# Causal masking of the first key block in key-major attention moved from a score-side matmul to a GpSimd select on the probabilities

A Trainium2 kernel in raw Bass, reviewed for correctness before it was run.

## The reference

~~~python
import numpy as np
import jax
import jax.numpy as jnp
def _softmax(x, axis=-1):
    return jax.nn.softmax(x, axis=axis)
def _gelu(x):
    return jax.nn.gelu(x, approximate=True)
def _silu(x):
    return jax.nn.silu(x)
def _sigmoid(x):
    return jax.nn.sigmoid(x)
def _layernorm(x, axis=-1, eps=1e-05):
    m = jnp.mean(x, axis=axis, keepdims=True)
    v = jnp.var(x, axis=axis, keepdims=True)
    return (x - m) / jnp.sqrt(v + eps)
def _scatter_add(tgt, idx, src, axis=0):
    return tgt.at[idx].add(src)
def _segment_sum(src, seg, n):
    return jax.ops.segment_sum(src, seg, n)
kernel_name = 'mk_vit_tower_d1_tok_img1024_r4_cdf952'
def setup_inputs(seed: int=0):
    np.random.seed(seed)
    _w = jnp.asarray
    def _rec_inputs():
        import jax
        import jax.numpy as jnp
        _rk = jax.random.key(seed)
        x = jax.random.uniform(jax.random.fold_in(_rk, 1), (16, 3, 256, 256), jnp.float32, 0.0, 1)
        return x
    x = _rec_inputs()
    def _L0_tok_setup():
        import jax, jax.numpy as jnp
        import numpy as np
        _GRAY_W = (0.2989, 0.587, 0.114)
        key = jax.random.key(seed)
        x = jax.random.uniform(key, (32, 3, 256, 256), dtype=jnp.float32)
        sx = jnp.array([[-3.0, 0.0, 3.0], [-10.0, 0.0, 10.0], [-3.0, 0.0, 3.0]], dtype=jnp.float32)
        scharr = jnp.stack([sx, sx.T])[:, None, :, :]
        return {'x': x, 'scharr': scharr}
    _L0_tok_all = _L0_tok_setup()
    _L0_tok_in = {k: v for k, v in _L0_tok_all.items() if k in ('scharr',)}
    del _L0_tok_all
    def _L0_attn_setup():
        import math
        import jax, jax.numpy as jnp
        import numpy as np
        D_MODEL = 256
        N_HEADS = 16
        D_K = D_MODEL // N_HEADS
        D_C = 64
        B, S = (2, 512)
        key = jax.random.key(seed)
        ks = jax.random.split(key, 7)
        sd = lambda fan_in: 1.0 / math.sqrt(fan_in)
        return {'x': jax.random.normal(ks[0], (B, S, D_MODEL), dtype=jnp.float32), 'W_dq': jax.random.uniform(ks[1], (D_MODEL, D_C), minval=-sd(D_MODEL), maxval=sd(D_MODEL), dtype=jnp.float32), 'W_uq': jax.random.uniform(ks[2], (D_C, N_HEADS * D_K), minval=-sd(D_C), maxval=sd(D_C), dtype=jnp.float32), 'W_dkv': jax.random.uniform(ks[3], (D_MODEL, D_C), minval=-sd(D_MODEL), maxval=sd(D_MODEL), dtype=jnp.float32), 'W_uk': jax.random.uniform(ks[4], (D_C, N_HEADS * D_K), minval=-sd(D_C), maxval=sd(D_C), dtype=jnp.float32), 'W_uv': jax.random.uniform(ks[5], (D_C, N_HEADS * D_K), minval=-sd(D_C), maxval=sd(D_C), dtype=jnp.float32), 'W_o': jax.random.uniform(ks[6], (N_HEADS * D_K, D_MODEL), minval=-sd(N_HEADS * D_K), maxval=sd(N_HEADS * D_K), dtype=jnp.float32)}
    _L0_attn_all = _L0_attn_setup()
    _L0_attn_in = {k: v for k, v in _L0_attn_all.items() if k in ('W_dq', 'W_uq', 'W_dkv', 'W_uk', 'W_uv', 'W_o')}
    del _L0_attn_all
    def _L0_ffn_setup():
        import jax, jax.numpy as jnp
        import numpy as np
        key = jax.random.key(seed)
        kx, kw = jax.random.split(key)
        x = jax.random.normal(kx, (32, 1024, 256), dtype=jnp.float32)
        weight = jax.random.normal(kw, (256, 256), dtype=jnp.float32) * 0.01
        return {'x': x, 'weight': weight}
    _L0_ffn_all = _L0_ffn_setup()
    _L0_ffn_in = {k: v for k, v in _L0_ffn_all.items() if k in ('weight',)}
    del _L0_ffn_all
    return {'x': x, 'L0_tok_scharr': _L0_tok_in['scharr'], 'L0_attn_W_dq': _L0_attn_in['W_dq'], 'L0_attn_W_uq': _L0_attn_in['W_uq'], 'L0_attn_W_dkv': _L0_attn_in['W_dkv'], 'L0_attn_W_uk': _L0_attn_in['W_uk'], 'L0_attn_W_uv': _L0_attn_in['W_uv'], 'L0_attn_W_o': _L0_attn_in['W_o'], 'L0_ffn_weight': _L0_ffn_in['weight']}
def reference(x, L0_tok_scharr, L0_attn_W_dq, L0_attn_W_uq, L0_attn_W_dkv, L0_attn_W_uk, L0_attn_W_uv, L0_attn_W_o, L0_ffn_weight):
    import jax
    import jax.numpy as jnp
    def _L0_tok_ref(x, scharr):
        import jax, jax.numpy as jnp
        import numpy as np
        _GRAY_W = (0.2989, 0.587, 0.114)
        w = jnp.asarray(_GRAY_W, dtype=x.dtype)
        gray = jnp.einsum('bchw,c->bhw', x, w)[:, None]
        edges = jax.lax.conv_general_dilated(gray, scharr, window_strides=(1, 1), padding='SAME', dimension_numbers=('NCHW', 'OIHW', 'NCHW'))
        abs_edges = jnp.sqrt(jnp.square(edges))
        edge = abs_edges.sum(axis=1) / 2
        return edge
    def _L0_attn_ref(x, W_dq, W_uq, W_dkv, W_uk, W_uv, W_o):
        import math
        import jax, jax.numpy as jnp
        import numpy as np
        D_MODEL = 256
        N_HEADS = 16
        D_K = D_MODEL // N_HEADS
        D_C = 64
        B, S = (2, 512)
        Bx, Sx, _ = x.shape
        c_q = x @ W_dq
        Q = (c_q @ W_uq).reshape(Bx, Sx, N_HEADS, D_K)
        c_kv = x @ W_dkv
        K = (c_kv @ W_uk).reshape(Bx, Sx, N_HEADS, D_K)
        V = (c_kv @ W_uv).reshape(Bx, Sx, N_HEADS, D_K)
        scores = jnp.einsum('bqhd,bkhd->bhqk', Q, K) / math.sqrt(D_K)
        causal = jnp.tril(jnp.ones((Sx, Sx), dtype=bool))
        scores = jnp.where(causal, scores, -jnp.inf)
        attn = jax.nn.softmax(scores, axis=-1)
        out = jnp.einsum('bhqk,bkhd->bqhd', attn, V).reshape(Bx, Sx, N_HEADS * D_K)
        return out @ W_o
    def _L0_ffn_ref(x, weight):
        import jax, jax.numpy as jnp
        import numpy as np
        b_weight = jnp.sign(weight)
        return jnp.einsum('bsi,oi->bso', x, b_weight)
    h = _L0_tok_ref(x, L0_tok_scharr)
    h = h + _L0_attn_ref(_layernorm(h, axis=-1), L0_attn_W_dq, L0_attn_W_uq, L0_attn_W_dkv, L0_attn_W_uk, L0_attn_W_uv, L0_attn_W_o)
    h = h + _L0_ffn_ref(_layernorm(h, axis=-1), L0_ffn_weight)
    return h
_drawn_inputs = setup_inputs
def setup_inputs(seed=0):
    import zlib
    import numpy as np
    out = dict(_drawn_inputs(seed))
    spreads = {}
    factors = {'L0_attn_W_dq': 8.0, 'L0_attn_W_uq': 8.0, 'L0_attn_W_uk': 8.0}
    for name, (base, spread) in spreads.items():
        noise = np.random.default_rng([zlib.crc32(name.encode()), seed]).standard_normal(out[name].shape)
        drawn = base * np.exp(spread * noise) if base else spread * noise
        out[name] = jnp.asarray(drawn.astype(out[name].dtype))
    for name, factor in factors.items():
        out[name] = (out[name] * factor).astype(out[name].dtype)
    return out
~~~

## The kernel before

This version passed the check below.

Parts that the change does not touch are left out, as marked.

~~~python
import concourse.bass as bass
from concourse import mybir
from contextlib import ExitStack
F32 = mybir.dt.float32
BF16 = mybir.dt.bfloat16
ALU = mybir.AluOpType
ACT = mybir.ActivationFunctionType
AX = mybir.AxisListType
P = 128
IMAGES = 16
CH = 3
S = 256
D = 256
T = S // P
DC = 64
H = 16
DK = D // H
GRAY = (0.2989, 0.587, 0.114)
EPS = 1e-5
TAPS = 3
FILTERS = 2
RB = 32
NB = S // RB
RI = RB + TAPS - 1
KC = TAPS * RI
FOOT = TAPS * RB
ROW_LOADS = TAPS + RI - RB
W2 = D + 2
PARTS = 3
SLOTS = 2 * PARTS
SLOTS_OF_PART = (slice(0, 5, 4), slice(1, 6, 4), slice(2, 4))
PRODUCTS = 6
FROM_Q = ((0, 0), (1, 0), (0, 2))
FROM_K = ((4, 1), (4, 1), (3, 1))
OPERAND_LOADS = len(FROM_Q) + len(FROM_K)
KQ = PRODUCTS * DK
KM = KQ + PARTS
G = 4
NG = H // G
HALF = H // T
VW = 32
NQ = S // VW
MASK = -3.0e38
SCALE = DK ** -0.5
FIRST = -4
LAST = IMAGES + 2
H_RING = 5
V_RING = 4
ST_RING = 3
ON_VECTOR = 2
BY_SCALAR = 5
def live(n):
    return 0 <= n < IMAGES
def upto(n):
    return min(max(n + 1, 0), IMAGES)
def head_of(g, i):
    return (g // 2) * HALF + g % 2 + 2 * i
def need(engine, semaphore, count):
    if count > 0:
        engine.wait_ge(semaphore, count)
def build(nc, x, scharr, w_dq, w_uq, w_dkv, w_uk, w_uv, w_o, w_ffn, out):
    gray_dram = nc.dram_tensor("gray_padded", [IMAGES, S + 2, W2], F32, kind="Internal").ap()
    parts_dram = nc.dram_tensor("qk_parts", [IMAGES, SLOTS, T, P, S], BF16, kind="Internal").ap()
    with ExitStack() as ctx:
        def sb(name, shape, dt=F32):
            return ctx.enter_context(nc.sbuf_tensor(name, shape, dt))
        def sem(name):
            return ctx.enter_context(nc.semaphore(name))
        ident = sb("ident", [P, P])
        ident_bf = sb("ident_bf", [P, P], BF16)
        mask_qk = sb("mask_qk", [P, G, P], BF16)
        mask_kq = sb("mask_kq", [P, 2, P], BF16)
        ones = sb("ones", [PARTS * HALF, 2 * S], BF16)
        cap_kq = sb("cap_kq", [P, P])
        band = sb("band", [P, FILTERS, RB])
        w_c = sb("w_c", [P, T, 2 * DC])
        w_qk = sb("w_qk", [P, T, DK, HALF])
        w_v = sb("w_v", [P, D])
        w_out = sb("w_out", [P, T, D])
        w_sign = sb("w_sign", [P, T, D])
        power = sb("power", [P, T])
        taps = sb("taps", [P, FILTERS, TAPS])
        taps_row = sb("taps_row", [FOOT, FILTERS, TAPS, TAPS])
        diag = sb("diag", [P, TAPS, RB])
        zeros = sb("zeros", [IMAGES, W2])
        first = sb("first", [P, 1])
        raw_qk = sb("raw_qk", [P, D])
        raw_w = sb("raw_w", [P, T, D])
        above = sb("above", [P, T, D])
        signs = sb("signs", [P, T, D])
        x_sb = sb("x_sb", [P, 2, CH, T, D])
        gray = sb("gray", [P, 2, T, W2])
        rows = sb("rows", [P, 2, NB, D])
        edge = sb("edge", [P, T, FILTERS, D])
        h_ring = sb("h_ring", [P, H_RING, T, D])
# ... lines 96 to 112 left out
        top_rows = sb("top_rows", [PARTS * HALF, S], BF16)
        probs = sb("probs", [P, NG, G, S + P])
        u = sb("u", [P, T, 2, NQ, VW])
        recip = sb("recip", [P, T, 2, NQ])
# ... lines 117 to 128 left out
        bank = ctx.enter_context(nc.psum_tensor("bank", [P, 8, 512], F32))
# ... lines 130 to 132 left out
        ps_lo = bank[:, 2, :].rearrange("p (h s) -> p h s", s=P)
        ps_k0 = bank[:, 3:5, :].rearrange("p b (h s) -> p (b h) s", s=S)
        ps_k1 = bank[:, 5, :].rearrange("p (h s) -> p h s", s=P)
        ps_mt = bank[:, 5, :]
# ... lines 137 to 154 left out
        weights_in = sem("weights_in")
        cleared = sem("cleared")
        out_in = sem("out_in")
        zeroed = sem("zeroed")
        edges_out = sem("edges_out")
        warmed = sem("warmed")
        drawn = sem("drawn")
        bordered = sem("bordered")
        band_step = sem("band_step")
# ... lines 164 to 193 left out
        xt_done = sem("xt_done")
        xt_copied = sem("xt_copied")
        c_done = sem("c_done")
        c_copied = sem("c_copied")
        qk_done = sem("qk_done")
        v_done = sem("v_done")
        v_copied = sem("v_copied")
        part0_done = sem("part0_done")
        rest_done = sem("rest_done")
        key_part1_done = sem("key_part1_done")
        part1_done = sem("part1_done")
        part2_done = sem("part2_done")
        key_part2_done = sem("key_part2_done")
        hi_done = sem("hi_done")
        lo_done = sem("lo_done")
        max_hi_done = sem("max_hi_done")
        max_lo_done = sem("max_lo_done")
        cut = [sem(f"cut{i}") for i in range(4)]
        mt_done = sem("mt_done")
        mt_copied = sem("mt_copied")
        k0_done = sem("k0_done")
        k1_done = sem("k1_done")
        capped = sem("capped")
        exp0_done = sem("exp0_done")
        exp1_done = sem("exp1_done")
        o_done = sem("o_done")
        o_turned = sem("o_turned")
        recip_done = sem("recip_done")
        attn_done = sem("attn_done")
        at_done = sem("at_done")
        proj_done = sem("proj_done")
        top_proj_done = sem("top_proj_done")
        top_ffn_done = sem("top_ffn_done")
        top_z_done = sem("top_z_done")
        top_y_done = sem("top_y_done")
        y_done = sem("y_done")
        stats2_done = sem("stats2_done")
        mv2_done = sem("mv2_done")
        var2_done = sem("var2_done")
        less2_done = sem("less2_done")
        rstd2_done = sem("rstd2_done")
        shift2_done = sem("shift2_done")
        yn_done = sem("yn_done")
        yt_done = sem("yt_done")
        yt_copied = sem("yt_copied")
        ffn_done = sem("ffn_done")
        z_done = sem("z_done")
        block = ctx.enter_context(nc.Block())
        @block.sync
        def _(sp):
# ... lines 244 to 254 left out
            def load_rows(n):
# ... lines 256 to 258 left out
                if n < 2:
                    sp.wait_ge(edges_out, 32)
                for dx in range(TAPS):
                    sp.dma_start(rows[dx * RB:(dx + 1) * RB, n % 2, :, :],
                                 bass.AP(gray_dram.tensor, image + dx, [[W2, RB], [RB * W2, NB], [1, D]])
                                 ).then_inc(rows_in[n % 2], 16)
                for r in range(RI - RB):
                    sp.dma_start(rows[FOOT + r * TAPS:FOOT + (r + 1) * TAPS, n % 2, :, :],
                                 bass.AP(gray_dram.tensor, image + (RB + r) * W2,
                                         [[1, TAPS], [RB * W2, NB], [1, D]])
                                 ).then_inc(rows_in[n % 2], 16)
            def store_slots(n, slots, done):
# ... lines 271 to 279 left out
            def load_operands(n, hf):
                slot = T * P * S
                sp.wait_ge(parts_out[n % 2], 2 * 16 * (n // 2 + 1))
                need(sp, k1_done, NG * (n - ST_RING + 1))
                for j in range(len(FROM_Q)):
                    if j == 2:
                        sp.wait_ge(third_out[n % 2], 16 * (n // 2 + 1))
                    for st, (first, stride) in ((q_st, FROM_Q[j]), (k_st, FROM_K[j])):
                        sp.dma_start(st[j * 2 * DK:(j + 1) * 2 * DK, n % ST_RING, hf, :, :],
                                     bass.AP(parts_dram.tensor, (n * SLOTS + first) * slot + hf * P * S,
                                             [[HALF * S, DK], [stride * slot, 2], [1, HALF * S]])
                                     ).then_inc(st_in[n % ST_RING][hf], 16)
# ... lines 292 to 300 left out
            def load_taps():
                sp.dma_start(taps_row[:, :, :, :].rearrange("p f y x -> p (f y x)"),
                             bass.AP(scharr.tensor, scharr.offset, [[0, FOOT], [1, FILTERS * TAPS * TAPS]])
                             ).then_inc(taps_in, 16)
                for r in range(RI - RB):
                    sp.dma_start(taps[FOOT + r * TAPS:FOOT + (r + 1) * TAPS, :, :].unsqueeze(3),
                                 bass.AP(scharr.tensor, scharr.offset,
                                         [[1, TAPS], [TAPS * TAPS, FILTERS], [TAPS, TAPS], [1, 1]]),
                                 allow_slow_non_contiguous=True).then_inc(taps_in, 16)
            def load_outputs():
                sp.dma_start(raw_w[:, :, :], w_ffn.rearrange("(t p) i -> p t i", p=P)).then_inc(ffn_in, 16)
# ... lines 312 to 358 left out
                    store_z(i - 3)
                if live(i + 4):
                    load_rows(i + 4)
            sp.wait_ge(z_out[0], 16 * IMAGES // 2)
            sp.wait_ge(z_out[1], 16 * (IMAGES // 2 + 1))
        @block.gpsimd
        def _(pool):
            def draw_diagonals():
                for dx in range(TAPS):
                    if dx:
                        pool.wait_ge(drawn, dx)
                    part = diag[dx * RB:(dx + 1) * RB]
                    pool.affine_select(out=part, in_=part, compare_op=ALU.not_equal, fill=1.0,
                                       base=0, pattern=[[-1, TAPS], [-1, RB]],
                                       channel_multiplier=1).then_inc(drawn, 1)
                for dx in range(TAPS):
                    pool.wait_ge(drawn, TAPS + dx)
                    foot = diag[FOOT:P]
                    pool.affine_select(out=foot, in_=foot, compare_op=ALU.not_equal, fill=1.0,
                                       base=TAPS * RB - dx, pattern=[[-TAPS, TAPS], [-TAPS, RB]],
                                       channel_multiplier=1).then_inc(drawn, 1)
                pool.wait_ge(drawn, 2 * TAPS)
            def draw_masks():
                pool.wait_ge(cleared, 7)
                for m in (ident, ident_bf):
                    pool.affine_select(out=m[:, :], in_=m[:, :], compare_op=ALU.not_equal, fill=1.0, base=0,
                                       pattern=[[-1, P]], channel_multiplier=1).then_inc(drawn, 1)
                pool.affine_select(out=mask_qk[:, :, :], in_=mask_qk[:, :, :], compare_op=ALU.is_ge, fill=MASK,
                                   base=0, pattern=[[0, G], [-1, P]], channel_multiplier=1).then_inc(drawn, 1)
                pool.affine_select(out=mask_kq[:, :, :], in_=mask_kq[:, :, :], compare_op=ALU.is_ge, fill=MASK,
                                   base=0, pattern=[[0, 2], [1, P]], channel_multiplier=-1).then_inc(drawn, 1)
                pool.affine_select(out=cap_kq[:, :], in_=cap_kq[:, :], compare_op=ALU.is_ge, fill=MASK,
                                   base=0, pattern=[[1, P]], channel_multiplier=-1).then_inc(drawn, 1)
            def sum_edges(n):
                pool.wait_ge(abs_done, T * (n + 1))
                need(pool, y_done, upto(n - H_RING))
                need(pool, xn_done, T * upto(n - H_RING))
                pool.tensor_tensor(h_ring[:, n % H_RING, :, :], edge[:, :, 0, :], edge[:, :, 1, :],
                                   ALU.add).then_inc(h_done, 1)
            def root_x(n):
                pool.wait_ge(var_done, n + 1)
                pool.tensor_tensor(rstd[:, :], var[:, :], power[:, :], ALU.pow).then_inc(rstd_done, 1)
            def scale_x(n):
                pool.wait_ge(mv_done, T * (n + 1))
                need(pool, xn_done, T * n)
                pool.tensor_scalar(var[:, :], mv[:, :, 1], EPS, None, ALU.add).then_inc(var_done, 1)
                pool.tensor_scalar(less[:, :], mv[:, :, 0], -1.0, None, ALU.mult).then_inc(less_done, 1)
                pool.wait_ge(var_done, n + 1)
                pool.tensor_tensor(rstd[:, :], var[:, :], power[:, :], ALU.pow).then_inc(rstd_done, 1)
                pool.wait_ge(rstd_done, n + 1)
                pool.wait_ge(less_done, n + 1 - ON_VECTOR)
                pool.tensor_tensor(shift[:, :], less[:, :], rstd[:, :], ALU.mult).then_inc(shift_done, 1)
            def scale_y(n):
                pool.wait_ge(mv2_done, T * (n + 1))
# ... lines 413 to 417 left out
                pool.wait_ge(rstd2_done, n + 1)
                pool.wait_ge(less2_done, n + 1)
                pool.tensor_tensor(shift2[:, :], less2[:, :], rstd2[:, :], ALU.mult).then_inc(shift2_done, 1)
            def third_part(n):
                pool.wait_ge(part1_done, n + 1)
                pool.tensor_tensor(parts[:, n % 2, SLOTS_OF_PART[2], :, :], rest[:, :, :, :],
                                   parts[:, n % 2, SLOTS_OF_PART[1], :, :],
                                   ALU.subtract).then_inc(part2_done, 1)
            def cut_max(n, hf):
                k = 2 * n + hf + 1
                half = top[:, :, hf, :, :].rearrange("p t i x -> p t (i x)")
                pool.wait_ge(max_hi_done, NG * n + 2 * hf + 2)
                pool.wait_ge(max_lo_done, NG * n + 2 * hf + 2)
                need(pool, mt_done, k - 1)
                pool.tensor_copy(top_parts[:, :, 0, :], half).then_inc(cut[0], 1)
                pool.wait_ge(cut[0], k)
                pool.tensor_tensor(top_rest[:, :, :], half, top_parts[:, :, 0, :],
                                   ALU.subtract).then_inc(cut[1], 1)
                pool.wait_ge(cut[1], k)
                pool.tensor_copy(top_parts[:, :, 1, :], top_rest[:, :, :]).then_inc(cut[2], 1)
                pool.wait_ge(cut[2], k)
                pool.tensor_tensor(top_parts[:, :, 2, :], top_rest[:, :, :], top_parts[:, :, 1, :],
                                   ALU.subtract).then_inc(cut[3], 1)
            def rest_of_gray(n):
                g = gray[:, n % 2, :, 1:D + 1]
                k = (CH - 1) * (n - BY_SCALAR)
                pool.wait_ge(red_done, n + 1)
                pool.wait_ge(scaled, k + 1)
                pool.tensor_tensor(g, x_sb[:, n % 2, 1, :, :], g, ALU.add).then_inc(green_done, 1)
                pool.wait_ge(scaled, k + 2)
                pool.wait_ge(green_done, n + 1)
                pool.tensor_tensor(g, x_sb[:, n % 2, 2, :, :], g, ALU.add).then_inc(gray_done, 1)
            def normalize(n, c):
                k = T * n + c + 1
                pool.wait_ge(recip_done, k)
                need(pool, at_done, k - T)
                pool.tensor_tensor(attn[:, c, :, :, :].rearrange("p q x d -> p x q d"), u[:, c, :, :, 0:DK],
                                   recip[:, c, :, :].unsqueeze(3).to_broadcast([P, 2, NQ, DK]),
                                   ALU.mult).then_inc(attn_done, 1)
            pool.memset(zeros[:, :], 0.0).then_inc(zeroed, 1)
            pool.wait_ge(zeroed, 1)
            pool.memset(gray[:, :, :, 0:1], 0.0)
            pool.memset(gray[:, :, :, W2 - 1:W2], 0.0).then_inc(bordered, 1)
            pool.memset(power[:, :], -0.5).then_inc(cleared, 1)
            pool.memset(diag[:, :, :], 0.0).then_inc(cleared, 1)
            pool.wait_ge(bordered, 1)
            pool.wait_ge(cleared, 2)
            draw_diagonals()
            pool.memset(ident[:, :], 0.0).then_inc(cleared, 1)
            pool.memset(ident_bf[:, :], 0.0).then_inc(cleared, 1)
            pool.memset(mask_qk[:, :, :], 0.0).then_inc(cleared, 1)
            pool.memset(mask_kq[:, :, :], 0.0).then_inc(cleared, 1)
            pool.memset(cap_kq[:, :], -MASK).then_inc(cleared, 1)
            draw_masks()
            pool.memset(ones[:, :], 1.0).then_inc(ones_drawn, 1)
            pool.memset(v_ring[:, :, :, :, DK:VW], 1.0).then_inc(ones_set, 1)
            pool.wait_ge(drawn, 2 * TAPS + 5)
            pool.wait_ge(ones_set, 1)
            for n in range(ON_VECTOR):
                root_x(n)
            for i in range(LAST + 1):
                if live(i - 1):
                    cut_max(i - 1, 1)
                if i == 0:
                    cut_max(0, 0)
                if live(i + 2):
                    sum_edges(i + 2)
                    scale_x(i + 2)
                if live(i - 2):
                    normalize(i - 2, 1)
                if live(i + 1) and i + 1 >= ON_VECTOR:
                    third_part(i + 1)
                if live(i) and i:
                    cut_max(i, 0)
                if live(i + 4) and i > 0:
                    rest_of_gray(i + 4)
                if live(i - 1):
                    normalize(i - 1, 0)
                if live(i - 2):
                    scale_y(i - 2)
        @block.scalar
        def _(act):
            def load_projections():
                act.dma_start(w_c[:, :, 0:DC], w_dq.rearrange("(t p) c -> p t c", p=P)).then_inc(weights_in, 16)
                act.dma_start(w_c[:, :, DC:2 * DC], w_dkv.rearrange("(t p) c -> p t c", p=P)
                             ).then_inc(weights_in, 16)
                act.dma_start(raw_qk[0:DC, :], w_uq).then_inc(up_in, 16)
                act.dma_start(raw_qk[DC:2 * DC, :], w_uk).then_inc(up_in, 16)
                act.dma_start(w_v[DC:2 * DC, :], w_uv).then_inc(weights_in, 16)
            def set_ones():
                act.wait_ge(ones_drawn, 1)
                for s in range(ST_RING):
                    act.dma_start(k_st[KQ:KM, s, :, :, :].rearrange("p t h s -> p (t h s)"),
                                 ones[:, :]).then_inc(ones_in, 16)
            def first_gray(n):
                act.wait_ge(x_in[n % 2], 16 * (n // 2 + 1))
                need(act, gray_out[n % 2], 16 * (n // 2))
                nc.scalar.activation(gray[:, n % 2, :, 1:D + 1], x_sb[:, n % 2, 0, :, :],
                                     ACT.Copy, scale=GRAY[0]).then_inc(red_done, 1)
            def scale_colors(n):
                first_gray(n)
                for c in range(1, CH):
# ... lines 520 to 554 left out
            def copy_v(n):
                act.wait_ge(v_done, n + 1)
                act.wait_ge(ones_set, 1)
                need(act, o_done, NG * upto(n - V_RING))
                nc.scalar.copy(v_ring[:, n % V_RING, :, :, 0:DK],
                               ps_v.rearrange("p t (h d) -> p t h d", d=DK)).then_inc(v_copied, 1)
# ... lines 561 to 567 left out
            def exp_first(n, g):
                at = NG * n + g
                act.wait_ge(k0_done, at + 1)
                need(act, o_done, at - NG + 1)
                nc.scalar.activation(probs[:, g, :, 0:S], ps_k0, ACT.Exp, scale=SCALE).then_inc(exp0_done, 1)
            def exp_second(n, g):
                at = NG * n + g
                act.wait_ge(capped, at + 1)
                nc.scalar.activation(probs[:, g, :, S:S + P], ps_k1, ACT.Exp, scale=SCALE).then_inc(exp1_done, 1)
            def normalize_y(n):
                act.wait_ge(shift2_done, n + 1)
# ... lines 579 to 662 left out
        def _(dve):
            def make_band():
                dve.wait_ge(taps_in, (1 + RI - RB) * 16)
                for dx in range(TAPS):
                    shift_rows = slice(dx * RB, (dx + 1) * RB)
                    nc.vector.tensor_copy(taps[shift_rows, :, :],
                                          taps_row[shift_rows, :, :, dx]).then_inc(taps_ready, 1)
                dve.wait_ge(taps_ready, TAPS)
                dve.wait_ge(drawn, 2 * TAPS)
                done = 0
                for f in range(FILTERS):
                    nc.vector.tensor_scalar(band[0:KC, f, :], diag[0:KC, 0, :], taps[0:KC, f, 0:1], None,
                                            ALU.mult).then_inc(band_step, 1)
                    done += 1
                    for dy in range(1, TAPS):
                        dve.wait_ge(band_step, done)
                        nc.vector.scalar_tensor_tensor(band[0:KC, f, :], diag[0:KC, dy, :], taps[0:KC, f, dy:dy + 1],
# ... lines 680 to 742 left out
            def max_hi(n, g):
                if g % 2 == 0:
                    need(dve, cut[1], 2 * n - 1 + g // 2)
                dve.wait_ge(hi_done, NG * n + g + 1)
                nc.vector.tensor_reduce(top[:, 1, g // 2, :, g % 2], ps_hi, AX.X, ALU.max,
                                        negate=True).then_inc(max_hi_done, 1)
            def max_lo(n, g):
                dve.wait_ge(lo_done, NG * n + g + 1)
                nc.vector.tensor_reduce(top[:, 0, g // 2, :, g % 2], ps_lo, AX.X, ALU.max,
                                        negate=True).then_inc(max_lo_done, 1)
            def cap(n, g):
                dve.wait_ge(k1_done, NG * n + g + 1)
                nc.vector.tensor_tensor(ps_k1, ps_k1, cap_kq[:, :].unsqueeze(1).to_broadcast([P, G, P]),
                                        ALU.min).then_inc(capped, 1)
            def turn_values(n, g):
                c, x = g // 2, g % 2
                dve.wait_ge(o_done, NG * n + g + 1)
                need(dve, attn_done, T * (n - 1) + c + 1)
                nc.vector.transpose(u[:, c, x, :, :].rearrange("p q d -> p (q d)"), ps_o).then_inc(o_turned, 1)
            def invert(n, c):
                dve.wait_ge(o_turned, NG * n + 2 * c + 2)
                nc.vector.reciprocal(recip[:, c, :, :], u[:, c, :, :, DK]).then_inc(recip_done, 1)
            def turn_attn(n, c):
# ... lines 766 to 814 left out
            for i in range(LAST + 1):
# ... lines 816 to 879 left out
                if live(i):
                    max_lo(i, 3)
        @block.tensor
        def _(pe):
            two = G // 2
            def turn(dst, src, done):
                for c in range(T):
                    for t in range(T):
                        last = nc.tensor.transpose(dst[:, c, t * P:(t + 1) * P],
                                                   src[:, t, c * P:(c + 1) * P], ident[:, :])
                last.then_inc(done, 1)
            def product(dst, src_t, w, done, top_done=None):
                for t in range(T):
                    for c in range(T):
                        last = nc.tensor.matmul(dst[t], src_t[:, c, t * P:(t + 1) * P], w[:, c, :],
                                                start=(c == 0), stop=(c == T - 1))
                    if t == 0 and top_done:
                        last.then_inc(top_done, 1)
                last.then_inc(done, 1)
            def filters(n):
                pe.wait_ge(rows_in[n % 2], ROW_LOADS * 16 * (n // 2 + 1))
                edges = ps_edge2 if n == 2 else ps_edge
                need(pe, max_hi_done, NG * upto(n - 3))
                need(pe, abs_done, T * n)
                for t in range(T):
                    for f in range(FILTERS):
                        for b in range(P // RB):
                            last = nc.tensor.matmul(edges[b * RB:(b + 1) * RB, t, f, :], band[0:KC, f, :],
                                                    rows[0:KC, n % 2, t * (P // RB) + b, :],
                                                    start=True, stop=True)
                    last.then_inc(filters_done, 1)
            def turn_x(n):
                pe.wait_ge(xn_done, T * (n + 1))
                need(pe, o_turned, NG * upto(n - 4) + (1 if live(n - 3) else 0) + (n == 3))
                need(pe, rest_done, 2 * n)
                need(pe, yt_copied, upto(n - 5))
                turn(ps_xt, xn, xt_done)
            def compress(n):
                pe.wait_ge(xt_copied, n + 1)
                need(pe, o_turned, NG * upto(n - 4) + (2 if live(n - 3) else 0))
                for c in range(T):
                    last = nc.tensor.matmul(ps_c, w_c[:, c, :], xn_t[:, c, :], start=(c == 0), stop=(c == T - 1))
                last.then_inc(c_done, 1)
            def expand_qk(n):
                pe.wait_ge(c_copied, n + 1)
                need(pe, o_turned, NG * upto(n - 4) + (3 if live(n - 3) else 0))
                need(pe, v_copied, upto(n - 1))
                need(pe, y_done, upto(n - 4))
                for t in range(T):
                    for i, low in ((0, 0), (1, DC)):
                        last = nc.tensor.matmul(ps_qk[i][:, t, :],
                                                w_qk[low:low + DC, t, :, :].rearrange("p d h -> p (d h)"),
                                                c_t[low:low + DC, :], start=True, stop=True)
                last.then_inc(qk_done, 1)
            def expand_v(n):
                pe.wait_ge(c_copied, n + 1)
                pe.wait_ge(rest_done, 2 * (n + 1))
                for t in range(T):
                    last = nc.tensor.matmul(ps_v[:, t, :], c_t[DC:2 * DC, t * P:(t + 1) * P], w_v[DC:2 * DC, :],
                                            start=True, stop=True)
                last.then_inc(v_done, 1)
            def hi_scores(n, g):
                q = q_st[0:KQ, n % ST_RING, g // 2, :, :]
                k = k_st[0:KQ, n % ST_RING, g // 2, :, :]
                if g % 2 == 0:
                    pe.wait_ge(st_in[n % ST_RING][g // 2], OPERAND_LOADS * 16 * (n // ST_RING + 1))
                need(pe, max_hi_done, NG * n + g)
                if g == 0:
                    need(pe, abs_done, T * upto(n + 2) if n else T * 2)
                for b in range(2):
                    for i in range(b * two, (b + 1) * two):
                        hh = g % 2 + 2 * i
                        nc.tensor.matmul(ps_hi[:, i, :], q[:, hh, P:S], k[:, hh, :],
                                         start=(i == b * two), stop=False, skip_group_check=True)
                    last = nc.tensor.matmul(ps_hi[:, b * two:(b + 1) * two, P:S], ident_bf[:, :],
                                            mask_qk[:, 0:two, :], start=False, stop=True,
                                            skip_group_check=True)
                last.then_inc(hi_done, 1)
            def lo_scores(n, g):
                q = q_st[0:KQ, n % ST_RING, g // 2, :, :]
                k = k_st[0:KQ, n % ST_RING, g // 2, :, :]
                need(pe, max_lo_done, NG * n + g)
                for i in range(G):
                    hh = g % 2 + 2 * i
                    nc.tensor.matmul(ps_lo[:, i, :], q[:, hh, 0:P], k[:, hh, 0:P],
                                     start=(i == 0), stop=False, skip_group_check=True)
                nc.tensor.matmul(ps_lo[:, :, :], ident_bf[:, :], mask_qk[:, :, :], start=False, stop=True,
                                 skip_group_check=True).then_inc(lo_done, 1)
            def key_scores_first(n, g):
                q = q_st[0:KM, n % ST_RING, g // 2, :, :]
                k = k_st[0:KM, n % ST_RING, g // 2, :, :]
                if g % 2 == 0:
                    pe.wait_ge(row_in[g // 2], 16 * (n + 1))
                if n == 0 and g == 0:
                    pe.wait_ge(abs_done, T * 3)
                need(pe, exp0_done, NG * n + g)
                for b in range(2):
                    for i in range(b * two, (b + 1) * two):
                        hh = g % 2 + 2 * i
                        nc.tensor.matmul(ps_k0[:, i, :], k[:, hh, 0:P], q[:, hh, :],
                                         start=(i == b * two), stop=False, skip_group_check=True)
                    last = nc.tensor.matmul(ps_k0[:, b * two:(b + 1) * two, 0:P], ident_bf[:, :],
                                            mask_kq[:, 0:two, :], start=False, stop=True,
                                            skip_group_check=True)
                last.then_inc(k0_done, 1)
            def key_scores_second(n, g):
                q = q_st[0:KM, n % ST_RING, g // 2, :, :]
                k = k_st[0:KM, n % ST_RING, g // 2, :, :]
                need(pe, exp1_done, NG * n + g)
                if g == 1:
                    need(pe, mt_copied, 2 * (n + 1))
                if g == 3:
                    need(pe, mt_copied, 2 * (n + 1) + (1 if live(n + 1) else 0))
                for i in range(G):
                    hh = g % 2 + 2 * i
                    last = nc.tensor.matmul(ps_k1[:, i, :], k[:, hh, P:S], q[:, hh, P:S],
                                            start=True, stop=True)
                last.then_inc(k1_done, 1)
            def values(n, g):
                at = NG * n + g
                if g == 0:
                    pe.wait_ge(v_copied, n + 1)
                pe.wait_ge(exp1_done, at + 1)
                need(pe, o_turned, at)
                if g == 0:
                    need(pe, yt_copied, upto(n - 2))
                if g == 0 and n == 0:
                    pe.wait_ge(rest_done, 2 * 3)
                if g == 1:
                    need(pe, xt_copied, upto(n + 3) if n else 3)
                if g == 2:
                    need(pe, c_copied, upto(n + 3))
                if g == 3:
                    need(pe, rest_done, 2 * upto(n + 3))
                for i in range(G):
                    nc.tensor.matmul(ps_o[i * VW:(i + 1) * VW, :], v_ring[:, n % V_RING, 0, head_of(g, i), :],
                                     probs[:, g, i, 0:S], start=True, stop=False, skip_group_check=True)
                for i in range(G):
                    last = nc.tensor.matmul(ps_o[i * VW:(i + 1) * VW, P:S],
                                            v_ring[:, n % V_RING, 1, head_of(g, i), :],
                                            probs[:, g, i, S:S + P], start=False, stop=True,
                                            skip_group_check=True)
                last.then_inc(o_done, 1)
            def turn_max(n, hf):
                pe.wait_ge(cut[3], 2 * n + hf + 1)
                if hf:
                    need(pe, exp1_done, NG * n + 1)
                else:
                    need(pe, exp1_done, NG * upto(n - 2) + (3 if live(n - 1) else 0))
                need(pe, mt_copied, 2 * n + hf)
                for t in range(T):
                    last = nc.tensor.matmul(ps_mt[0:PARTS * HALF, t * P:(t + 1) * P],
                                            top_parts[:, t, :, :].rearrange("p c h -> p (c h)"),
                                            ident_bf[:, :], start=True, stop=True)
                last.then_inc(mt_done, 1)
            def project(n):
                pe.wait_ge(at_done, T * (n + 1))
                if n == IMAGES - 1:
                    pe.wait_ge(max_lo_done, NG * IMAGES)
                    product(ps_y_last, a_t[:, n % 2, :, :], w_out, proj_done, top_proj_done)
                    return
# ... lines 1041 to 1043 left out
            def turn_y(n):
                pe.wait_ge(yn_done, T * (n + 1))
                if n >= IMAGES - 3:
                    pe.wait_ge(max_hi_done, NG * IMAGES)
                    pe.wait_ge(yt_copied, n)
                    turn(ps_yt_last, yn, yt_done)
                    return
                need(pe, o_turned, NG * upto(n + 1))
                need(pe, rest_done, 2 * upto(n + 4))
                turn(ps_yt, yn, yt_done)
            def feed_forward(n):
                pe.wait_ge(yt_copied, n + 1)
                need(pe, v_copied, upto(n + 4))
                if n >= IMAGES - 2:
                    pe.wait_ge(z_done, n)
                if n == IMAGES - 1:
                    pe.wait_ge(y_done, n + 1)
                    product(ps_z_last, yn_t, w_sign, ffn_done, top_ffn_done)
                    return
                product((ps_z[:, 0, :], ps_z[:, 1, :]), yn_t, w_sign, ffn_done)
            def keep_warm(count):
                for _ in range(count):
                    nc.tensor.matmul(bank[:, 5, :], ident_bf[:, :], mask_qk[:, :, :], start=True, stop=True)
            pe.wait_ge(drawn, 2 * TAPS + 5)
            keep_warm(36)
            pe.wait_ge(band_ready, 1)
            for i in range(FIRST, LAST + 1):
                if i == 1:
                    pe.wait_ge(ones_in, ST_RING * 16)
                if live(i - 1):
                    key_scores_first(i - 1, 0)
                    key_scores_second(i - 1, 0)
                if i == 1:
                    turn_x(2)
                if live(i - 2):
                    values(i - 2, 3)
                if live(i):
                    hi_scores(i, 0)
                    lo_scores(i, 0)
                if live(i - 3):
                    turn_y(i - 3)
                if i == 1:
                    compress(2)
                if live(i - 1):
                    turn_max(i - 1, 1)
                if live(i + 1) and i not in (0, 1):
                    expand_v(i + 1)
# ... lines 1091 to 1159 left out
_INS = ['x', 'L0_tok_scharr', 'L0_attn_W_dq', 'L0_attn_W_uq', 'L0_attn_W_dkv', 'L0_attn_W_uk',
        'L0_attn_W_uv', 'L0_attn_W_o', 'L0_ffn_weight']
def kernel(**inputs):
# ... lines 1163 to 1165 left out
    from concourse.bass_utils import run_bass_kernel_spmd as _run
    nc = _bacc.Bacc("TRN2", target_bir_lowering=False, num_devices=1)
    arrays, args = {}, []
    for name in _INS:
        a = _np.ascontiguousarray(inputs[name])
        arrays[f"in_{name}"] = a
        args.append(nc.dram_tensor(f"in_{name}", a.shape, _mybir.dt.from_np(a.dtype), kind="ExternalInput").ap())
    out = nc.dram_tensor("out_dram", (IMAGES, S, D), F32, kind="ExternalOutput").ap()
# ... lines 1174 to 1177 left out
~~~

## The change

The causal mask of the first key block was added in PSUM by an extra identity matmul per bank before the exponential. This version drops `mask_kq` and those matmuls. Each head's scores become one standalone matmul, ScalarE exponentiates all 256 query columns, and GpSimd then zeroes the entries whose key comes after the query, using `affine_select` in place on `probs`. A new semaphore, `selected`, holds the value matmuls until the select is done, and the select calls are interleaved with the existing GpSimd work to relieve TensorE.

~~~diff
--- before.py
+++ after.py
@@ -68,9 +68,8 @@
             return ctx.enter_context(nc.semaphore(name))
         ident = sb("ident", [P, P])
         ident_bf = sb("ident_bf", [P, P], BF16)
         mask_qk = sb("mask_qk", [P, G, P], BF16)
-        mask_kq = sb("mask_kq", [P, 2, P], BF16)
         ones = sb("ones", [PARTS * HALF, 2 * S], BF16)
         cap_kq = sb("cap_kq", [P, P])
         band = sb("band", [P, FILTERS, RB])
         w_c = sb("w_c", [P, T, 2 * DC])
@@ -213,8 +212,9 @@
         mt_copied = sem("mt_copied")
         k0_done = sem("k0_done")
         k1_done = sem("k1_done")
         capped = sem("capped")
+        selected = sem("selected")
         exp0_done = sem("exp0_done")
         exp1_done = sem("exp1_done")
         o_done = sem("o_done")
         o_turned = sem("o_turned")
@@ -378,16 +378,14 @@
                                        base=TAPS * RB - dx, pattern=[[-TAPS, TAPS], [-TAPS, RB]],
                                        channel_multiplier=1).then_inc(drawn, 1)
                 pool.wait_ge(drawn, 2 * TAPS)
             def draw_masks():
-                pool.wait_ge(cleared, 7)
+                pool.wait_ge(cleared, 6)
                 for m in (ident, ident_bf):
                     pool.affine_select(out=m[:, :], in_=m[:, :], compare_op=ALU.not_equal, fill=1.0, base=0,
                                        pattern=[[-1, P]], channel_multiplier=1).then_inc(drawn, 1)
                 pool.affine_select(out=mask_qk[:, :, :], in_=mask_qk[:, :, :], compare_op=ALU.is_ge, fill=MASK,
                                    base=0, pattern=[[0, G], [-1, P]], channel_multiplier=1).then_inc(drawn, 1)
-                pool.affine_select(out=mask_kq[:, :, :], in_=mask_kq[:, :, :], compare_op=ALU.is_ge, fill=MASK,
-                                   base=0, pattern=[[0, 2], [1, P]], channel_multiplier=-1).then_inc(drawn, 1)
                 pool.affine_select(out=cap_kq[:, :], in_=cap_kq[:, :], compare_op=ALU.is_ge, fill=MASK,
                                    base=0, pattern=[[1, P]], channel_multiplier=-1).then_inc(drawn, 1)
             def sum_edges(n):
                 pool.wait_ge(abs_done, T * (n + 1))
@@ -437,8 +435,13 @@
                 pool.tensor_copy(top_parts[:, :, 1, :], top_rest[:, :, :]).then_inc(cut[2], 1)
                 pool.wait_ge(cut[2], k)
                 pool.tensor_tensor(top_parts[:, :, 2, :], top_rest[:, :, :], top_parts[:, :, 1, :],
                                    ALU.subtract).then_inc(cut[3], 1)
+            def select_causal(n, g):
+                pool.wait_ge(exp0_done, NG * n + g + 1)
+                part = probs[:, g, :, 0:P]
+                pool.affine_select(out=part, in_=part, compare_op=ALU.is_ge, fill=0.0, base=0,
+                                   pattern=[[0, G], [1, P]], channel_multiplier=-1).then_inc(selected, 1)
             def rest_of_gray(n):
                 g = gray[:, n % 2, :, 1:D + 1]
                 k = (CH - 1) * (n - BY_SCALAR)
                 pool.wait_ge(red_done, n + 1)
@@ -465,14 +468,13 @@
             draw_diagonals()
             pool.memset(ident[:, :], 0.0).then_inc(cleared, 1)
             pool.memset(ident_bf[:, :], 0.0).then_inc(cleared, 1)
             pool.memset(mask_qk[:, :, :], 0.0).then_inc(cleared, 1)
-            pool.memset(mask_kq[:, :, :], 0.0).then_inc(cleared, 1)
             pool.memset(cap_kq[:, :], -MASK).then_inc(cleared, 1)
             draw_masks()
             pool.memset(ones[:, :], 1.0).then_inc(ones_drawn, 1)
             pool.memset(v_ring[:, :, :, :, DK:VW], 1.0).then_inc(ones_set, 1)
-            pool.wait_ge(drawn, 2 * TAPS + 5)
+            pool.wait_ge(drawn, 2 * TAPS + 4)
             pool.wait_ge(ones_set, 1)
             for n in range(ON_VECTOR):
                 root_x(n)
             for i in range(LAST + 1):
@@ -481,19 +483,28 @@
                 if i == 0:
                     cut_max(0, 0)
                 if live(i + 2):
                     sum_edges(i + 2)
+                if live(i - 1):
+                    select_causal(i - 1, 0)
+                if live(i + 2):
                     scale_x(i + 2)
                 if live(i - 2):
                     normalize(i - 2, 1)
                 if live(i + 1) and i + 1 >= ON_VECTOR:
                     third_part(i + 1)
+                if live(i - 1):
+                    select_causal(i - 1, 1)
                 if live(i) and i:
                     cut_max(i, 0)
                 if live(i + 4) and i > 0:
                     rest_of_gray(i + 4)
                 if live(i - 1):
+                    select_causal(i - 1, 2)
+                if live(i - 1):
                     normalize(i - 1, 0)
+                if live(i - 1):
+                    select_causal(i - 1, 3)
                 if live(i - 2):
                     scale_y(i - 2)
         @block.scalar
         def _(act):
@@ -972,16 +983,11 @@
                     pe.wait_ge(row_in[g // 2], 16 * (n + 1))
                 if n == 0 and g == 0:
                     pe.wait_ge(abs_done, T * 3)
                 need(pe, exp0_done, NG * n + g)
-                for b in range(2):
-                    for i in range(b * two, (b + 1) * two):
-                        hh = g % 2 + 2 * i
-                        nc.tensor.matmul(ps_k0[:, i, :], k[:, hh, 0:P], q[:, hh, :],
-                                         start=(i == b * two), stop=False, skip_group_check=True)
-                    last = nc.tensor.matmul(ps_k0[:, b * two:(b + 1) * two, 0:P], ident_bf[:, :],
-                                            mask_kq[:, 0:two, :], start=False, stop=True,
-                                            skip_group_check=True)
+                for i in range(G):
+                    hh = g % 2 + 2 * i
+                    last = nc.tensor.matmul(ps_k0[:, i, :], k[:, hh, 0:P], q[:, hh, :], start=True, stop=True)
                 last.then_inc(k0_done, 1)
             def key_scores_second(n, g):
                 q = q_st[0:KM, n % ST_RING, g // 2, :, :]
                 k = k_st[0:KM, n % ST_RING, g // 2, :, :]
@@ -999,8 +1005,9 @@
                 at = NG * n + g
                 if g == 0:
                     pe.wait_ge(v_copied, n + 1)
                 pe.wait_ge(exp1_done, at + 1)
+                pe.wait_ge(selected, at + 1)
                 need(pe, o_turned, at)
                 if g == 0:
                     need(pe, yt_copied, upto(n - 2))
                 if g == 0 and n == 0:
@@ -1063,9 +1070,9 @@
                 product((ps_z[:, 0, :], ps_z[:, 1, :]), yn_t, w_sign, ffn_done)
             def keep_warm(count):
                 for _ in range(count):
                     nc.tensor.matmul(bank[:, 5, :], ident_bf[:, :], mask_qk[:, :, :], start=True, stop=True)
-            pe.wait_ge(drawn, 2 * TAPS + 5)
+            pe.wait_ge(drawn, 2 * TAPS + 4)
             keep_warm(36)
             pe.wait_ge(band_ready, 1)
             for i in range(FIRST, LAST + 1):
                 if i == 1:
~~~

## The check

The check is the build for the chip, then a run in the instruction-level simulator with its race detector on. The run must end, and the outputs must be finite and agree with the reference within bounds. The ways it can end:

A. it passes
B. a data race: two accesses to the same memory (SBUF, PSUM or DRAM) that nothing orders, a PSUM bank conflict among them
C. a semaphore race: a wait that different increments can meet, or an increment or clear that is not ordered with a wait and can change what the wait sees
D. deadlock or hang: instructions wait on each other for ever, whether the build finds the cycle, the simulator stops, or the run times out
E. NaN or inf turns up in an output or on the way
F. wrong values: finite, but they differ from the reference by more than the check allows
G. a read of memory that was never written or still holds another tile's data, or an access out of bounds
H. the build refuses the kernel: no space, an operand or instruction that the hardware rules do not allow, or a check of the builder such as low-precision accumulation
I. the chip stops the program with an error

## The review, before the run

**Numerics of the unmasked exponential (least trusted).** The diagonal block of `ps_k0` now reaches `activation(probs[:, g, :, 0:S], ps_k0, ACT.Exp, scale=SCALE)` with its future keys intact.

The subtracted maximum is still causal. `lo_scores` adds `mask_qk` before `max_lo`, so query 0 subtracts only s(0,0). Nothing bounds s(k,q) − max(q) for k > q.

The inputs make this gap large:
- A normalised row has norm about 16.
- `W_dq`×8 is uniform ±0.5 (std 0.289), so c_q has std about 4.6.
- `W_uq`×8 is uniform ±1 (std 0.577), so Q has std about 21.
- c_kv has std about 0.58, and with `W_uk`×8, K has std about 2.7.
- A 16-term dot product has std about 21·2.7·4 ≈ 228, or about 57 after `SCALE` = 0.25.

For query 0, the largest of 127 future keys is near +140, while s(0,0) is around 0 ± 57. The exponent therefore commonly exceeds 88.7, where fp32 exp overflows. With 16 images × 16 heads and many early queries, overflow to +inf is practically certain.

The old path added −3e38 first, so exp gave 0. The second key block is still protected before its exp by `cap`, which takes the `ALU.min` with `cap_kq`. Block 0 lost its equivalent.

`affine_select` is a replacement, so a true select would turn inf into 0 and the output could still be right. However, `probs` holds inf between `exp0_done` and `selected`. A run that checks instruction results for finiteness stops at the first `exp_first`, image 0, group 0.

**Select geometry.** The partition is the key and the free index is the query. `pattern=[[0, G], [1, P]], channel_multiplier=-1` with `is_ge` keeps q − k ≥ 0, the same predicate as the removed mask. Query columns 128–255 need no mask for keys 0–127. Safe.

**`probs` ordering.**
- Write then select: `pool.wait_ge(exp0_done, NG * n + g + 1)`.
- Select then read: `pe.wait_ge(selected, at + 1)`.
- Reuse: `exp_first` of the next image waits on `o_done` for the same group, which follows `selected`.
- `exp_second` writes columns 256–383, disjoint from the selected 0–127. Interleaved columns written without mutual order already passed, as in the two `w_c` loads.

**Counts.**
- `cleared` now has power, diag, ident, ident_bf, mask_qk and cap_kq, which is 6 and matches `wait_ge(cleared, 6)`.
- `drawn` is 6 diagonal steps plus 4, which matches both edited waits of `2 * TAPS + 4`. `make_band` waits for 6.
- `selected` rises once per (n, g) in order, 64 in all, from one engine. The last wait is 64.

**PSUM.** Each head writes its own 256 columns, two heads per bank, with `start=True, stop=True`. The Trainium skill's PSUM page says a starting matmul clears the bank's written bits but not its data. No later matmul accumulates there, so the neighbouring head survives. Bank reuse still waits on `exp0_done`. GpSimd touches only SBUF.

**Deadlock through the in-order GpSimd queue.**
- Select (i−1,0) follows `sum_edges(i+2)`. Its edges were already required by `hi_scores(i,0)`, ahead of `values(i-1,0)`.
- Select (i−1,1) follows `scale_x(i+2)`. For i > 1, `values(i-1,1)` already needed `xt_copied` of image i+2, hence that scaling.
- Select (i−1,2) follows `cut_max(i,0)`. `key_scores_second(i-1,3)` already needs that cut's `mt_copied`.
- Select (i−1,3) comes before `scale_y(i-2)`. This would cycle if ScalarE ran `normalize_y(i-2)` ahead of `exp_first(i-1,3)`. The middle of the ScalarE, VectorE and TensorE loops is not shown, so a small risk remains. `turn_y(i-3)` in TensorE's trip i points to a later placement.

**Build.** One 3-D in-place fp32 select of a kind already used, and one more semaphore. Nothing illegal seen.

Chances: A 24%, B 2%, C 1%, D 7%, E 61%, F 3%, G 1%, H 1%, I 0%.

Forecast: E.

## The result

The version produced NaN or inf.

~~~text
NonfiniteError: dt.float32@bank_set+1536:[[4096, 128], [1, 1024]]_acted has 92 nonfinite elements, 0.0701904296875%
~~~

## Why

**The fault.** The change deleted the mask that `key_scores_first` applied before the exponential. It put a mask after the exponential in its place.

The old code added `mask_kq` (`MASK = -3.0e38` where the key follows the query) to `ps_k0[:, ..., 0:P]` through an identity matmul. The exponential of such an entry is 0. The new code leaves the raw score in PSUM: `last = nc.tensor.matmul(ps_k0[:, i, :], k[:, hh, 0:P], q[:, hh, :], start=True, stop=True)`. Then `nc.scalar.activation(probs[:, g, :, 0:S], ps_k0, ACT.Exp, scale=SCALE)` exponentiates all of it. `select_causal` zeroes the future keys only afterwards, behind `pool.wait_ge(exp0_done, NG * n + g + 1)`.

**Why the removed entries overflow.** The maximum carried by the extra operand rows (`KM = KQ + PARTS`) comes from `hi_scores` and `lo_scores`. Both still add `mask_qk`, so it covers only permitted keys. For a permitted pair the shifted score is at most about 0 and exp is at most about 1. For a forbidden pair nothing bounds it.

fp32 exp overflows above about 88.7. With `SCALE` = 0.25 that is a raw gap of about 355. `setup_inputs` multiplies `W_dq`, `W_uq` and `W_uk` by 8 each, so a score carries a factor of 512. Early queries, whose maximum covers few keys, are the likeliest to be exceeded by that much.

**The message.** `bank_set+1536:[[4096, 128], [1, 1024]]` decodes as `ps_k0`:
- A row of 4096 is 8 banks of 512 fp32.
- Offset 1536 is the start of bank 3.
- 1024 elements are banks 3 and 4, the slice `bank[:, 3:5, :]`.

The suffix `_acted` fits the result of the activation on that operand. 128·1024 = 131072 elements, and 92 of them is 0.0701904296875%, as printed. Only 4·(128·127/2) = 32512 entries per call are forbidden, so 92 is a small share of the exposed ones. The run stopped at the activation, so that call's select could not yet have cleared its result.

**Repair.** None is shown. The repair best supported is to restore the removed score mask, since the version before passed with it. That means the `mask_kq` tile, its memset, its `affine_select`, the two-bank loop in `key_scores_first`, `wait_ge(cleared, 7)` and both `2 * TAPS + 5` waits. `select_causal` and `selected` then become redundant and can go. As a partial revert that keeps the select: not run.

A version that keeps TensorE free of the mask matmul would mirror `cap`. VectorE would take `ALU.min` of `ps_k0[:, :, 0:P]` with `cap_kq`, after `k0_done`, and `exp_first` would wait on a semaphore for it. `cap_kq` has key on the partition and query on the free axis, so it fits this block too. Not run.

Either one would remove the cause, because the exponential would no longer see an argument unbounded above. The lowered `cleared` and `drawn` counts, the new `selected` waits and the select calls interleaved in the GpSimd loop do not explain this message.

**Not settled.** The message names no image or group. It does not say inf or NaN; inf follows from the arithmetic. The run ended before it could show whether the selected output would match, whether the GpSimd order can deadlock, or whether the race detector accepts `select_causal` beside `exp_second`.

## On a chip

Harm on a chip is not shown. If `affine_select` truly replaces forbidden entries, an overflowed exponential becomes 0 before the value matmul reads it and the result could be right; if it combined them arithmetically, inf could become NaN in the output. This rests on the code's order of events; nothing shown tells how the select treats inf, or what the chip's exp returns for an overflowing finite argument.

## The review in hindsight

The review was right. The deciding step was to compare the maximum with what is exponentiated: "The subtracted maximum is still causal", so "Nothing bounds s(k,q) − max(q) for k > q". It then put numbers on the gap from the scaled weights and noticed that the second block keeps its `ALU.min` ahead of its exp.

It also saw that the final output might still be correct and that the intermediate would be what stops the run, which is what the message on the activation's result shows.

Two points are weaker. It named image 0, group 0 as the place, which the message does not confirm. It also said, rightly, that `select_causal` and `exp_second` touch disjoint columns, but the precedent it gave for interleaved columns, the two `w_c` loads, is weak. Those are DMAs, not two compute engines, and this run ended without showing a verdict on the case.

## What to carry to other kernels

When a mask moves from before an exponential to after it, check what bounds the argument of the entries the mask used to remove. A maximum taken only over permitted entries does not bound the others. Compute the gap from the input scales against about 88.7 for fp32. A later select that would discard the entry does not help if the run checks each instruction's result for finiteness, so cap or mask the score first.
